# A change to a kernel

A Trainium2 kernel in raw Bass. Each change is traced through the code before it is run; then its result is given, and at the end why.

## The inputs

From the reference program:

~~~python
kernel_name = 'mk_gnn_preln_d2_gnn_r8_0da2e2'
~~~

The reference program's inputs, by name, type and shape:

~~~text
x: float32 [12500, 32]
src: int32 [200000]
dst: int32 [200000]
edge_attr_3: float32 [200000, 3]
L0_gnn_stn1_w: float32 [125, 1, 64]
L0_gnn_stn1_b: float32 [64]
L0_gnn_stn2_w: float32 [125, 64, 64]
L0_gnn_stn2_b: float32 [64]
L0_gnn_stn3_w: float32 [64, 64]
L0_gnn_stn3_b: float32 [64]
L0_gnn_stn4_w: float32 [64, 3]
L0_gnn_stn4_b: float32 [3]
L0_gnn_conv_w: float32 [125, 32, 32]
L0_gnn_conv_b: float32 [32]
L1_gnn_W_gat: float32 [32, 128]
L1_gnn_attn_l: float32 [4, 32]
L1_gnn_attn_r: float32 [4, 32]
L1_gnn_W_ih: float32 [96, 128]
L1_gnn_W_hh: float32 [96, 32]
L1_gnn_b_ih: float32 [96]
L1_gnn_b_hh: float32 [96]
~~~

## The kernel

This version passes the check below. Parts that the changes do not touch are left out, as marked.

~~~python
from contextlib import ExitStack
import concourse.bass as bass
from concourse import mybir
F32 = mybir.dt.float32
BF16 = mybir.dt.bfloat16
I32 = mybir.dt.int32
U32 = mybir.dt.uint32
ALU = mybir.AluOpType
ACT = mybir.ActivationFunctionType
X = mybir.AxisListType.X
P = 128
N = 12500
E = 200000
NB = -(-N // P)
NP = NB * P
NT = 1568
EP = P * NT
LAST = E - (P - 1) * NT
G = 8
NG = NT // G
WN = 4
NW = P // WN
NQ = NW // G
SPREADS = 4
ROW = 8
EPS = 1e-5
FEAT = 32
HID = 64
K = 125
HEADS = 4
BIG = 1e30
BT = 18
BANKS = 4
KEEP = 20
BROWS = BT * P
PARTS = (slice(0, 112), slice(112, P - 1))
TAIL = BROWS
SLOPE = 0.2
KNOTS = (1.0, -3.0, 2.0, -2.0)
PIECE = 112
PIECES = NT // PIECE
GW = FEAT + HEADS
RUN = 40
BLANK = 14
AT_RING = 4
AT_SLOT = 8
AT_TURNS = NT // (AT_RING * AT_SLOT)
AT_TURN_BITS = (AT_RING * AT_SLOT * P).bit_length() - 1
RING = 4
SET = 7
GW2 = NW // 2
SLOT_OF = (4, 4)
RWORDS = HID + KEEP
def bc(ap, shape):
    return ap.to_broadcast(shape)
class Chain:
    def __init__(self, eng, sem):
        self.eng, self.sem, self.n = eng, sem, 0
    def __call__(self, ins):
        self.n += 1
        ins.then_inc(self.sem, 1)
        self.eng.wait_ge(self.sem, self.n)
def allocators(nc, ctx):
    def sb(name, shape, dt=F32):
        return ctx.enter_context(nc.sbuf_tensor(name, shape, dt))
    def ps(name, shape, dt=F32):
        return ctx.enter_context(nc.psum_tensor(name, shape, dt))
    def sem(name):
        return ctx.enter_context(nc.semaphore(name))
    return sb, ps, sem
# ... lines 71 to 74 left out
        def _(pool):
            pool.iota(c.ramp_i[:, :], pattern=[[1, P]], base=0, channel_multiplier=0).then_inc(ready, 1)
            pool.iota(c.part_i[:, :], pattern=[[0, 1]], base=0, channel_multiplier=1).then_inc(ready, 1)
# ... lines 78 to 106 left out
    shape = [P, NB, FEAT]
# ... lines 108 to 119 left out
def node_view(dram, f):
    return dram.rearrange("(b p) f -> p b f", p=P)
# ... lines 122 to 154 left out
        def _(act):
            act.wait_ge(var_ready, 1)
            act.activation(stat[:, 2, :], stat[:, 1, :], ACT.Sqrt).then_inc(std_ready, 1)
# ... lines 158 to 183 left out
def count_and_prefix(nc, c, d, sem):
# ... lines 185 to 189 left out
    with nc.Block() as block, ExitStack() as ctx:
        sb, ps, _ = allocators(nc, ctx)
        lo_hot, hi_hot = sb("cnt_lo", [P, 2, G, P], BF16), sb("cnt_hi", [P, 2, G, NB], BF16)
        last_lo, last_hi = sb("cnt_last_lo", [P, PIECES, P], BF16), sb("cnt_last_hi", [P, PIECES, NB], BF16)
        piece, piece_at = sb("cnt_piece", [P, NB, PIECE], I32), sb("cnt_piece_at", [P, NB], U32)
# ... lines 195 to 215 left out
        def _(dve):
# ... lines 217 to 225 left out
            def prefix(k, cnt):
                chain(dve.tensor_copy(tot_sb[:, k, :], total[:, k * P:k * P + NB]))
                chain(dve.tensor_tensor_scan(c.scan[:, :], bc(c.ones[:, 0:1], [P, NB]), tot_sb[:, k, :], 0.0,
                                             ALU.mult, ALU.add))
                chain(dve.tensor_tensor(c.scan[:, :], c.scan[:, :], tot_sb[:, k, :], ALU.subtract))
                chain(dve.tensor_tensor(c.base[:, k, :], c.scan[:, :], within[:, k * P:k * P + NB], ALU.add))
# ... lines 232 to 237 left out
            with dve.Fori(0, NG // 2) as i:
                for u in range(2):
                    dve.wait_ge(free, i * 2 + u + 1)
                    at = bass.ds((i * 2 + u) * G, G)
                    dve.tensor_tensor(lo_hot[:, u, :, :], bc(c.ramp_bf[:, :].unsqueeze(1), [P, G, P]),
                                      bc(c.src_lo[:, at].unsqueeze(2), [P, G, P]), ALU.is_equal).then_inc(made, 1)
                    dve.tensor_tensor(hi_hot[:, u, :, :], bc(c.ramp_bf[:, 0:NB].unsqueeze(1), [P, G, NB]),
                                      bc(c.src_hi[:, at].unsqueeze(2), [P, G, NB]), ALU.is_equal).then_inc(made, 1)
            dve.wait_ge(counted, 3)
            chain(dve.tensor_copy(c.deg[:, :], count[0][:, 0:NB]))
            dve.sem_inc(pe_ready, 1)
            dve.wait_ge(fetched, NB * 16)
            for k in range(0, NB, SET):
                at = slice(k, k + SET)
                chain(dve.tensor_tensor(below[:, :, :], piece[:, at, :], bc(node_i[:, at].unsqueeze(2), [P, SET, PIECE]),
                                        ALU.is_lt))
                chain(dve.tensor_reduce(lower[:, at], below[:, :, :], X, ALU.add))
            chain(dve.scalar_tensor_tensor(start[:, 0:NB], c.base[:, 1, :], float(PIECE), lower[:, :], ALU.mult, ALU.add))
            chain(dve.memset(start[:, NB:NB + 1], float(EP)))
# ... lines 257 to 310 left out
            chain(dve.tensor_reduce(fullest[:, 1:2], over[:, :], X, ALU.add))
            chain(dve.tensor_copy(c.block_passes[:, 0:1], fullest[:, 1:2]))
            dve.wait_ge(act_c, 1)
            last = N // WN
            chain(dve.tensor_tensor(fill[:, 0:last], starts[:, 1:last + 1], starts[:, 0:last], ALU.subtract))
            chain(dve.tensor_reduce(fullest[:, 0:1], fill[:, 0:last], X, ALU.max))
            chain(dve.tensor_scalar(fullest[:, 1:2], fullest[:, 0:1], float(P - 1), float(P), ALU.add, ALU.max))
            chain(dve.tensor_copy(full_i[:, :], fullest[:, 1:2]))
            chain(dve.tensor_scalar(c.pass_count[:, 0:1], full_i[:, :], 7, None, ALU.logical_shift_right))
        @block.gpsimd
        def _(pool):
            pool.wait_ge(placed, 1)
            for b in range(NB):
                pool.indirect_dma_start(
                    out=piece[:, b, :], out_offset=None, in_=d.dst_key,
                    in_offset=bass.IndirectOffsetOnAxis(ap=piece_at[:, b:b + 1], axis=0)).then_inc(fetched, 16)
        @block.tensor
        def _(pe):
            pe.wait_ge(last_made, 2)
            for j in range(PIECES):
                last = pe.matmul(count[1][:, 0:NB], last_lo[:, j, :], last_hi[:, j, :], start=(j == 0),
                                 stop=(j == PIECES - 1))
            last.then_inc(counted, 1)
            pe.matmul(count[0][:, 0:NB], c.zeros[:, 0:P], c.zeros[:, 0:NB], start=True, stop=False).then_inc(free, 2)
            pe.wait_ge(pe_ready, 1)
            def sums(k, cnt):
                pe.matmul(total[:, k * P:k * P + NB], c.ones[:, :], cnt, start=True, stop=True)
                pe.matmul(within[:, k * P:k * P + NB], c.after[:, :], cnt, start=True, stop=True).then_inc(counted, 1)
            sums(1, c.base[:, 1, :])
            with pe.Fori(0, NG // 2) as i:
                for u in range(2):
                    pe.wait_ge(made, i * 4 + u * 2 + 2)
                    for j in range(G):
                        last = pe.matmul(count[0][:, 0:NB], lo_hot[:, u, j, :], hi_hot[:, u, j, :],
                                         start=False, stop=False, skip_group_check=True)
                    last.then_inc(free, 1)
            pe.matmul(count[0][:, 0:NB], c.zeros[:, 0:P], c.zeros[:, 0:NB], start=False, stop=True).then_inc(counted, 1)
            pe.wait_ge(pe_ready, 2)
            sums(0, c.deg[:, :])
            pe.wait_ge(pe_ready, 3)
            pe.transpose(turned[0:NB, 0:P], c.base[:, 0, :], c.ident[:, :])
            pe.matmul(after_ps[:, 0:NB], follow[:, :], start[:, 0:NB], start=True, stop=False)
            pe.matmul(after_ps[:, 0:NB], corner[:, :], start[:, 1:NB + 1], start=False, stop=True).then_inc(counted, 1)
            pe.wait_ge(pe_ready, 4)
            pe.transpose(turned[0:1, 2 * P:3 * P], most[:, :], c.ident[:, :]).then_inc(counted, 1)
        @block.sync
        def _(sp):
            sp.wait_ge(off_made, 1)
            sp.dma_start(d.off[0].rearrange("(b w) -> b w", w=NW), off[:, :]).then_inc(stored, 16)
            sp.wait_ge(stored, 16)
            sp.dma_start(starts[0:1, :], d.off[0].rearrange("(a w) -> a w", a=1)).then_inc(stored, 16)
            sp.wait_ge(stored, 32)
            sp.sem_inc(act_c, 1)
def sort_edges(nc, c, d, sem):
    hots_made = sem("rk_hots_made")
    turned = sem("rk_turned")
    lo_ready = sem("rk_lo_ready")
    cols_made = sem("rk_cols_made")
    rows_made = sem("rk_rows_made")
    looked = sem("rk_looked")
    updated = sem("rk_updated")
    table_ready = sem("rk_table_ready")
    sums = sem("rk_sums")
    place_made = sem("rk_place_made")
    rec_ready = sem("rk_rec_ready")
    scattered = c.scattered
    pool_turn = sem("rk_pool_turn")
    tail_made = sem("rk_tail_made")
    earlier_made = sem("rk_earlier_made")
    blank_made, blank_stored = sem("rk_blank_made"), sem("rk_blank_stored")
    with nc.Block() as block, ExitStack() as ctx:
        sb, ps, _ = allocators(nc, ctx)
        lo_hot, hi_hot = sb("rk_lo", [P, 2, G, P], BF16), sb("rk_hi", [P, 2, G, NB], BF16)
        lo_t = sb("rk_lo_t", [P, 2, G, P])
        table = sb("rk_table", [P, 2, NB])
        junk, junk_l = sb("rk_junk", [P, 2, G // 2, 3, P], BF16), sb("rk_junk_l", [P, 2, G, NB], BF16)
        earlier = sb("rk_earlier", [P, 2, P])
        in_tile, before = sb("rk_in_tile", [P, 2, G]), sb("rk_before", [P, 2, G])
        place = sb("rk_place", [P, 2, G], U32)
        rec = sb("rk_rec", [P, 2, G, ROW])
        cols = sb("rk_cols", [P, 2, G])
        tail = sb("rk_tail", [P, 2, TAIL // P // 2 * ROW])
        blank = sb("rk_blank", [P, BLANK, GW])
        lo_ps = ps("rk_lo_ps", [P, G, P], BF16)
        rows = ps("rk_rows_ps", [P, 2, G, P])
        look = ps("rk_look_ps", [P, 2, 512])
        run = ps("rk_run_ps", [P, 512])
        @block.vector
        def _(dve):
            def hots(g, u):
                at = bass.ds(g * G, G)
                dve.tensor_tensor(lo_hot[:, u, :, :], bc(c.ramp_bf[:, :].unsqueeze(1), [P, G, P]),
                                  bc(c.src_lo[:, at].unsqueeze(2), [P, G, P]), ALU.is_equal).then_inc(hots_made, 1)
                dve.tensor_tensor(hi_hot[:, u, :, :], bc(c.ramp_bf[:, 0:NB].unsqueeze(1), [P, G, NB]),
                                  bc(c.src_hi[:, at].unsqueeze(2), [P, G, NB]), ALU.is_equal).then_inc(hots_made, 1)
            dve.memset(tail[:, :, :], -1.0).then_inc(tail_made, 1)
            dve.memset(blank[:, :, :], 0.0).then_inc(blank_made, 1)
            dve.memset(earlier[:, 0, :], 1.0).then_inc(earlier_made, 1)
            dve.tensor_copy(earlier[:, 1, :], c.before[:, :]).then_inc(earlier_made, 1)
            dve.wait_ge(earlier_made, 2)
            dve.sem_inc(sums, 4)
            dve.sem_inc(place_made, 2)
            hots(0, 0)
            with dve.Fori(0, NG // 2) as i:
                for u in range(2):
                    g = i * 2 + u
                    dve.wait_ge(updated, g * (G // 2) + 1)
                    hots(g + 1, 1 - u)
                    dve.wait_ge(rows_made, g + 1)
                    dve.wait_ge(place_made, g + 1)
                    for j in range(G):
                        odd = j % 2
                        dve.scalar_tensor_tensor(
                            junk[:, u, j // 2, odd:2 * odd + 1, :], rows[:, u, j - odd:j + 1, :],
                            c.src[:, bass.ds(g * G + j, 1)], earlier[:, 1 - odd:2, :], ALU.is_equal, ALU.mult,
                            accum_out=in_tile[:, u, j:j + 1]).then_inc(sums, 1)
                        dve.wait_ge(looked, g * G + j + 1)
                        dve.tensor_tensor_reduce(junk_l[:, u, j, :], look[:, j % 2, 0:NB], hi_hot[:, u, j, :], 1.0, 0.0,
                                                 ALU.mult, ALU.add, before[:, u, j:j + 1]).then_inc(sums, 1)
                    dve.wait_ge(sums, (g + 1) * 2 * G + 4)
                    dve.wait_ge(scattered[u], i * (16 * G) + 16)
                    dve.tensor_tensor(place[:, u, :], in_tile[:, u, :], before[:, u, :], ALU.add)\
                        .then_inc(place_made, 1)
        @block.sync
        def _(sp):
            rows_v = d.rows4[0:EP, :].rearrange("(k p t) w -> k p (t w)", p=P, t=BLANK)
            sp.wait_ge(blank_made, 1)
            with sp.Fori(0, NT // BLANK) as k:
                sp.dma_start(rows_v[bass.ds(k, 1), :, :].rearrange("k p w -> (k p) w"),
                             blank[:, :, :].rearrange("p t w -> p (t w)")).then_inc(blank_stored, 16)
            sp.dma_start(d.rows4[EP:EP + P, :], blank[:, 0, :]).then_inc(blank_stored, 16)
            sp.dma_start(d.rows[EP:EP + P, :], blank[:, :, :].rearrange("p t w -> p (t w)")[:, 0:RWORDS])\
                .then_inc(blank_stored, 16)
            sp.wait_ge(blank_stored, (NT // BLANK + 2) * 16)
        @block.tensor
        def _(pe):
            def turn(g, u):
                pe.wait_ge(hots_made, g * 2 + 2)
                if not (isinstance(g, int) and g == 0):
                    pe.wait_ge(lo_ready, g * 4)
                for j in range(G):
                    last = pe.transpose(lo_ps[:, j, :], lo_hot[:, u, j, :], c.ident_bf[:, :])
                last.then_inc(turned, 1)
            def rows_of(g, u, k):
                if k == 0:
                    pe.wait_ge(cols_made, g + 1)
                for j in (2 * k, 2 * k + 1):
                    last = pe.matmul(rows[:, u, j, :], bc(cols[:, u, j:j + 1], [P, P]), c.ident[:, :],
                                     start=True, stop=True)
                if k == G // 2 - 1:
                    last.then_inc(rows_made, 1)
            pe.matmul(run[:, 0:NB], c.ident[:, :], c.base[:, 0, :], start=True, stop=True).then_inc(updated, 1)
            turn(0, 0)
            for k in range(G // 2):
                rows_of(0, 0, k)
            with pe.Fori(0, NG // 2) as i:
                for u in range(2):
                    g = i * 2 + u
                    for k in range(G // 2):
                        pe.wait_ge(lo_ready, g * 4 + k + 1)
                        pe.wait_ge(table_ready, g * (G // 2) + k + 1)
                        for j in (2 * k, 2 * k + 1):
                            last = pe.matmul(run[:, 0:NB], lo_hot[:, u, j, :], hi_hot[:, u, j, :],
                                             start=False, stop=True, skip_group_check=True)
                        last.then_inc(updated, 1)
                        for j in (2 * k, 2 * k + 1):
                            pe.wait_ge(sums, g * 2 * G + 2 * j + 2)
                            pe.matmul(look[:, j % 2, 0:NB], lo_t[:, u, j, :], table[:, k % 2, :],
                                      start=True, stop=True).then_inc(looked, 1)
                        if k == 1:
                            turn(g + 1, 1 - u)
                        rows_of(g + 1, 1 - u, k)
        @block.scalar
        def _(act):
            def take_cols(g, u):
                act.activation(cols[:, u, :], c.src[:, bass.ds(g * G, G)], ACT.Copy).then_inc(cols_made, 1)
            def take_lo(u, q):
                act.activation(lo_t[:, u, 2 * q:2 * q + 2, :], lo_ps[:, 2 * q:2 * q + 2, :], ACT.Copy)\
                    .then_inc(lo_ready, 1)
            take_cols(0, 0)
            act.wait_ge(updated, 1)
            act.activation(table[:, 0, :], run[:, 0:NB], ACT.Copy).then_inc(table_ready, 1)
            act.wait_ge(turned, 1)
            for q in range(4):
                take_lo(0, q)
            with act.Fori(0, NG // 2) as i:
                for u in range(2):
                    g = i * 2 + u
                    act.wait_ge(rows_made, g + 1)
                    take_cols(g + 1, 1 - u)
                    act.wait_ge(scattered[u], i * (16 * G) + 16)
                    act.activation(rec[:, u, :, :], c.rec[:, bass.ds(g * G, G), :], ACT.Copy).then_inc(rec_ready, 1)
                    for k in range(G // 2):
                        act.wait_ge(updated, g * (G // 2) + k + 2)
                        act.activation(table[:, (k + 1) % 2, :], run[:, 0:NB], ACT.Copy).then_inc(table_ready, 1)
                        if k == 2:
                            act.wait_ge(turned, g + 2)
                        if k >= 2:
                            take_lo(1 - u, 2 * k - 4)
                            take_lo(1 - u, 2 * k - 3)
        @block.gpsimd
        def _(pool):
            pool.wait_ge(tail_made, 1)
            for u in range(2):
                at = EP + u * (TAIL // 2)
                pool.dma_start(d.rec[at:at + TAIL // 2, :].rearrange("(p t) w -> p (t w)", p=P), tail[:, u, :])\
                    .then_inc(scattered[u], 16)
            with pool.Fori(0, NG // 2) as i:
                for u in range(2):
                    g = i * 2 + u
                    pool.wait_ge(place_made, g + 3)
                    pool.wait_ge(rec_ready, g + 1)
                    pool.sem_inc(pool_turn, 1)
                    for j in range(G):
                        pool.indirect_dma_start(
                            out=d.rec, out_offset=bass.IndirectOffsetOnAxis(ap=place[:, u, j:j + 1], axis=0),
                            in_=rec[:, u, j, :], in_offset=None).then_inc(scattered[u], 16)
            for u in range(2):
                pool.wait_ge(scattered[u], (NG // 2) * 16 * G + 16)
def block_loop(eng, passes, body, before=None, end=None):
    n = eng.value_load(passes, min_val=1, max_val=EP // BROWS + 1)
    with eng.Fori(0, n) as o:
        if before is not None:
            before(o)
        with eng.Fori(0, NB // 2) as h:
            for u in range(2):
                body(h * 2 + u, o * (NB // 2) + h, u)
        if end is not None:
            end(o)
class Offsets:
    def __init__(self, sb, sem, name, first, n, count):
        self.first, self.count = first, count
        self.now = sb(f"{name}_off_now", [1, n], I32)
        self.ready = sem(f"{name}_off_ready")
        self.taken = sem(f"{name}_off_taken")
    def load(self, sp):
        sp.dma_start(self.now[0:1, :], self.first).then_inc(self.ready, 16)
    def next_pass(self, sp, o):
        sp.wait_ge(self.ready, o + 16)
        sp.sem_inc(self.taken, 1)
    def step(self, dve, o):
        dve.wait_ge(self.ready, o + 16)
        dve.tensor_scalar(self.now[:, :], self.now[:, :], float(self.count), float(EP), ALU.add, ALU.min)\
            .then_inc(self.ready, 1)
        dve.wait_ge(self.ready, o + 17)
        dve.sem_inc(self.taken, 1)
def hat_sides(act, c, pos, hat, sides, bend, bent, count, ready):
    for j, knot, scale in ((0, 0, -4.0), (4, 1, 4.0)):
        act.activation(hat[:, :, :, j], pos, ACT.Relu, bias=c.knots[:, knot:knot + 1], scale=scale)
    for k, knot, scale in ((0, 2, -4.0), (1, 3, 4.0)):
        act.activation(sides[:, :, :, k], pos, ACT.Relu, bias=c.knots[:, knot:knot + 1], scale=scale)
    act.activation(bend, pos, ACT.Abs, bias=c.knots[:, 3:4], scale=4.0).then_inc(bent, 1)
    act.wait_ge(bent, count)
    act.activation(hat[:, :, :, 2], bend, ACT.Relu, bias=c.knots[:, 0:1], scale=-1.0).then_inc(ready, 1)
def conv_of_ones(nc, c, d, sem, conv_out):
    loaded = [sem(f"c1_loaded{u}") for u in range(2)]
    weight_loaded = sem("c1_weight")
    seq = sem("c1_seq")
    mark_made = sem("c1_mark_made")
    basis_made = sem("c1_basis_made")
    summed = sem("c1_summed")
    sums_taken = sem("c1_sums_taken")
    mixed = sem("c1_mixed")
    added = sem("c1_added")
    cleared = sem("c1_cleared")
    copied = sem("c1_copied")
    kept = sem("c1_kept")
    indexed = sem("c1_indexed")
# ... lines 579 to 582 left out
    with nc.Block() as block, ExitStack() as ctx:
# ... lines 584 to 591 left out
        mark = sb("c1_mark", [P, 2, BT, P])
        sums = sb("c1_sums", [K, 2, P])
        wsb = sb("c1_w", [K, HID])
        offsets = Offsets(sb, sem, "c1", c.block_start[0:1, 0, :], NB, BROWS)
# ... lines 596 to 598 left out
        def _(sp):
            offsets.load(sp)
            sp.dma_start(wsb[:, :], d.stn1_w.rearrange("k i o -> k (i o)")).then_inc(weight_loaded, 16)
            def next_pass(o):
                offsets.next_pass(sp, o)
            def body(b, pair, u):
                sp.wait_ge(summed, pair * 2 + u + 1)
                sp.wait_ge(copied, (pair * 2 + u) * 2 + 2)
                off = sp.value_load(offsets.now[0:1, bass.ds(b, 1)], min_val=0, max_val=EP)
                sp.dma_start(rin[:, u, :, :], d.rec[bass.ds(off, BROWS), :].rearrange("(p t) w -> p t w", t=BT))\
                    .then_inc(loaded[u], 16)
            block_loop(sp, c.block_passes[:, 0:1], body, before=next_pass)
# ... lines 611 to 619 left out
                def after_step(n):
                    dve.wait_ge(seq, item * steps + n)
                def make_mark(t):
                    w = slice(t, t + half)
                    dve.tensor_tensor(mark[:, u, w, :], bc(rel[:, w].unsqueeze(2), [P, half, P]),
                                      bc(c.ramp[:, :].unsqueeze(1), [P, half, P]), ALU.is_equal).then_inc(mark_made, 1)
                def make_basis(t):
                    w = slice(t, t + half)
                    dve.tensor_tensor(basis[:, u, w, :, :],
                                      bc(plane[:, u, w, :, :].rearrange("p t a b -> p t (a b)").unsqueeze(3),
                                         [P, half, 25, 5]),
                                      bc(hat[:, u, w, 2, :].unsqueeze(2), [P, half, 25, 5]), ALU.mult)\
                        .then_inc(basis_made, 1)
# ... lines 633 to 651 left out
            def next_pass(o):
                dve.wait_ge(kept, o * (NB * 16) + (NB * 16 + 32))
                offsets.step(dve, o)
            block_loop(dve, c.block_passes[:, 0:1], body, end=next_pass)
        @block.tensor
        def _(pe):
            pe.wait_ge(weight_loaded, 16)
            pe.matmul(back[0][0:1, 0:1], c.zeros[:, 0:1], c.zeros[:, 0:1], start=True, stop=True).then_inc(summed, 2)
            def mix(b, item, u):
                pe.wait_ge(added, item + 1)
                pe.matmul(back[u][:, 0:HID], c.ident[:, :],
                          conv_out[:, bass.ds(b, 1), :].rearrange("p b o -> p (b o)"), start=True, stop=False)
                pe.wait_ge(sums_taken, item + 3)
                pe.matmul(back[u][:, 0:HID], sums[:, u, :], wsb[:, :], start=False, stop=True).then_inc(mixed, 1)
            def body(b, pair, u):
                item = pair * 2 + u
# ... lines 668 to 680 left out
        def _(act):
# ... lines 682 to 687 left out
            def take(b, item, u):
                act.wait_ge(mixed, item + 1)
                act.activation(conv_out[:, bass.ds(b, 1), :].rearrange("p b o -> p (b o)"), back[u][:, 0:HID], ACT.Copy)\
                    .then_inc(added, 1)
            def prepare(b, pair, u):
                item = pair * 2 + u
                act.wait_ge(loaded[u], pair * 16 + 16)
                act.wait_ge(kept, item * 16 + 16)
                act.activation(keep[:, u, :, 0:1], rin[:, u, :, 0:1], ACT.Copy).then_inc(copied, 1)
                act.activation(keep[:, u, :, 1:4], rin[:, u, :, 2:5], ACT.Copy).then_inc(copied, 1)
                hat_sides(act, c, rin[:, u, :, 2:5], hat[:, u, :, :, :], sides[:, u, :, :, :], bend[:, u, :, :], bent,
                          item + 1, sides_made)
            def store(b, pair, u):
                item = pair * 2 + u
                act.wait_ge(copied, item * 2 + 6)
                act.wait_ge(hats_made, item * 2 + 2)
                act.wait_ge(kept, item * 16 + 32)
                act.sem_inc(act_turn, 1)
                off = act.value_load(offsets.now[0:1, bass.ds(b, 1)], min_val=0, max_val=EP)
                act.dma_start(d.rows[bass.ds(off, BROWS), HID:HID + KEEP].rearrange("(p t) w -> p t w", t=BT),
                              keep[:, u, :, :]).then_inc(kept, 16)
            def take_sums(item, u):
                act.wait_ge(summed, item + 3)
                act.activation(sums[:, u, :], acc[u][:, 0:P], ACT.Copy).then_inc(sums_taken, 1)
            n = act.value_load(c.block_passes[:, 0:1], min_val=1, max_val=EP // BROWS + 1)
            with act.Fori(0, n) as o:
# ... lines 714 to 730 left out
            act.wait_ge(indexed, 16)
def flow_conv(nc, c, d, sem, name, turn, table, width, feats, outs, weight, conv_out, moved):
    first_word = HID - width
    words = width + (KEEP if moved is None else 4)
# ... lines 735 to 768 left out
    with nc.Block() as block, ExitStack() as ctx:
        sb, ps, _ = allocators(nc, ctx)
        ring = sb(f"{name}_ring", [P, RING, slot, width])
        at = sb(f"{name}_at", [P, 2, RING, slot], U32)
        rin = sb(f"{name}_rin", [P, 2, GW2, words])
        rel = sb(f"{name}_rel", [P, GW2])
# ... lines 775 to 777 left out
        spread = sb(f"{name}_spread_sb", [P, 2, GW2, feats, WN])
        sums = sb(f"{name}_sums", [K, feats, P])
        wsb = sb(f"{name}_w", [K, feats, outs])
        mix_sb = sb(f"{name}_mix_sb", [P, P])
# ... lines 782 to 804 left out
        def _(pool):
            rows_v = d.rows[0:EP, first_word:HID].rearrange("(t p) w -> p t w", p=P)
            def take_places(t, h):
                pool.tensor_copy(at[:, h, :, :].rearrange("p u g -> p (u g)"), c.dst_at[:, bass.ds(t * tiles, tiles)])\
                    .then_inc(at_made, 1)
            def gather_slot(h, u):
                for j in range(slot):
                    pool.indirect_dma_start(
                        out=ring[:, u, j, :], out_offset=None, in_=table,
                        in_offset=bass.IndirectOffsetOnAxis(ap=at[:, h, u, j:j + 1], axis=0)).then_inc(gathered[u], 16)
            def store_slot(t, u):
                pool.wait_ge(gathered[u], t * (16 * slot) + 16 * slot)
                pool.sem_inc(pool_turn, 1)
                pool.dma_start(rows_v[:, bass.ds(t * tiles + u * slot, slot), :], ring[:, u, :, :]).then_inc(stored[u], 16)
            def slot_done(t, u):
                pool.wait_ge(stored[u], t * 16 + 16)
                pool.sem_inc(done, 1)
            def turn_of_slots(t, h, first=False, last=False):
                pool.wait_ge(at_made, t + 1)
                pool.sem_inc(pool_turn, 1)
                for u in range(RING):
                    gather_slot(h, u)
                    if u == 2 and not last:
                        take_places(t + 1, 1 - h)
                    if not (first and u == 0):
                        store_slot(t if u else t - 1, (u - 1) % RING)
                    if not (first and u < 2):
                        slot_done(t if u >= 2 else t - 1, (u - 2) % RING)
# ... lines 833 to 844 left out
        def _(sp):
# ... lines 846 to 853 left out
            def load_windows(o, b):
# ... lines 855 to 857 left out
                for q in range(2):
                    sp.wait_ge(spread_made, (o * NB + b) * (2 * pieces) + (q + 1) * pieces)
                    for half in range(2):
                        _, offs = nc.values_load_multi_w_load_instructions(
                            offsets.now[0:1, bass.ds(b * NW + (q * 2 + half) * G, G)], engines=(sp.engine,),
                            min_val=0, max_val=EP,
                            skip_runtime_bounds_check_because="prefix sums of EP counts, kept under EP by a pass's step")
                        for w in range(G):
                            sp.dma_start(rin[:, q, half * G + w, :],
# ... lines 867 to 883 left out
        def _(dve):
# ... lines 885 to 889 left out
            if moved is None:
# ... lines 891 to 893 left out
                dve.tensor_scalar(b3_neg[:, :], b3[:, :], -1.0, None, ALU.mult).then_inc(b_neg, 1)
            def follow(k, item, at):
                if moved is not None:
                    return
                if at == (0, 3):
                    dve.wait_ge(added, item + 2)
                    dve.scalar_tensor_tensor(v1[:, :], conv_out[:, bass.ds(k, 1), :].rearrange("p b o -> p (b o)"),
                                             c.rdeg[:, bass.ds(k, 1)], bias2[:, :], ALU.mult, ALU.add).then_inc(b_scaled, 1)
                elif at == (1, 1):
                    dve.wait_ge(b_lifted, item * 2 + 2)
                    dve.wait_ge(b_turned, item + 1)
                    dve.scalar_tensor_tensor(hid2[:, :], over1[:, :], -1.0, fall1[:, :], ALU.add, ALU.add)\
                        .then_inc(b_hidden, 1)
                elif at == (1, 7):
                    dve.wait_ge(b_opened, item * 2 + 3)
                    dve.wait_ge(b_moved, item + 1)
# ... lines 910 to 913 left out
                def after_step(n):
                    dve.wait_ge(seq, m * steps + n)
                def make_spread(*ks):
                    for k in ks:
                        w = slice(k * 2, k * 2 + 2)
                        dve.tensor_tensor(spread[:, q, w, :, :], bc(mark[:, q, w, :].unsqueeze(2), [P, 2, feats, WN]),
                                          bc(rin[:, q, w, 0:feats].unsqueeze(3), [P, 2, feats, WN]), ALU.mult)\
                            .then_inc(spread_made, 1)
                        dve.wait_ge(spread_made, (m + 2) * pieces + k + 1)
                        if not (isinstance(b, int) and b == 0):
                            follow(b - 1, item - 1, (q, k))
                def make_mark():
                    dve.tensor_tensor(mark[:, q, :, :], bc(rel[:, :].unsqueeze(2), [P, GW2, WN]),
                                      c.window_ramp[:, 2 * q:2 * q + 2, :, :].rearrange("p a g r -> p (a g) r"),
                                      ALU.is_equal).then_inc(seq, 1)
                def make_plane(h):
                    dve.tensor_tensor(plane[:, q, :, :, :], bc(h[:, :, 0, :].unsqueeze(3), [P, GW2, 5, 5]),
                                      bc(h[:, :, 1, :].unsqueeze(2), [P, GW2, 5, 5]), ALU.mult).then_inc(seq, 1)
                def make_basis(h):
                    for w in (slice(0, G), slice(G, GW2)):
                        dve.tensor_tensor(basis[:, q, w, :, :],
                                          bc(plane[:, q, w, :, :].rearrange("p g a b -> p g (a b)").unsqueeze(3),
                                             [P, G, 25, 5]),
                                          bc(h[:, w, 2, :].unsqueeze(2), [P, G, 25, 5]), ALU.mult)\
                            .then_inc(basis_made, 1)
                        if w.start == 0:
                            dve.wait_ge(basis_made, m * 2 + 1)
# ... lines 941 to 999 left out
        def _(pe):
            pe.sem_inc(summed, 2 * pieces)
            pe.wait_ge(weight_loaded, 16)
            def follow(item, k, at):
                if moved is not None:
                    return
                if at == (1, 2):
                    pe.wait_ge(b_hidden, item + 1)
                    pe.wait_ge(b_copied, item + 1)
                    pe.sem_inc(b_pe_turn, 1)
                    pe.transpose(turn_ps[0:HID, 0:P], hid2[:, :], c.ident[:, :]).then_inc(b_turned, 1)
                elif at == (1, 4):
                    pe.wait_ge(b_copied, item + 2)
                    pe.wait_ge(b_opened, item * 2 + 1)
                    pe.sem_inc(b_pe_turn, 1)
                    pe.matmul(deep_ps[0:HID, 0:P], w3[:, :], hid2_t[:, :], start=True, stop=True).then_inc(b_mixed, 1)
                elif at == (2, 0):
                    pe.wait_ge(b_deep, item + 1)
                    pe.wait_ge(b_rowed, item * 3 + 1)
# ... lines 1019 to 1041 left out
            def after(b, item):
                pe.wait_ge(taken, (item + 1) * (2 * pieces) + BANKS)
                each = feats // strips
                for i in range(each):
                    for k in range(strips):
                        f = k * each + i
                        last = pe.matmul(mix[k * outs:(k + 1) * outs, 0:P], wsb[:, f, :], sums[:, f, :],
                                         start=(i == 0), stop=(i == each - 1))
                last.then_inc(mixed, 1)
# ... lines 1051 to 1069 left out
        def _(act):
            act.sem_inc(taken, BANKS)
            def follow(k, item, at):
                if moved is not None:
                    return
                if at == (0, 5):
                    act.wait_ge(b_scaled, item + 1)
                    act.activation(under1[:, :], v1[:, :], ACT.Relu, scale=-1.0).then_inc(b_bent, 1)
                    act.activation(over1[:, :], v1[:, :], ACT.Relu).then_inc(b_lifted, 1)
                    act.wait_ge(b_bent, item + 1)
                    act.activation(fall1[:, :], under1[:, :], ACT.Exp, scale=-1.0).then_inc(b_lifted, 1)
                elif at == (1, 2):
                    act.wait_ge(b_turned, item + 2)
                    act.activation(hid2_t[:, :], turn_ps[0:HID, 0:P], ACT.Copy).then_inc(b_copied, 1)
                elif at == (1, 4):
                    act.wait_ge(b_mixed, item + 1)
                    act.activation(under2[:, :], deep_ps[0:HID, 0:P], ACT.Relu, bias=b3_neg[:, 0:1], scale=-1.0)\
# ... lines 1087 to 1089 left out
                    act.activation(fall2[:, :], under2[:, :], ACT.Exp, scale=-1.0).then_inc(b_opened, 1)
                elif at == (2, 0):
                    act.wait_ge(b_stored, item * 32 + 32)
                    act.activation(row[:, 0:FEAT], c.h[:, bass.ds(k, 1), :].rearrange("p b f -> p (b f)"), ACT.Copy)\
# ... lines 1094 to 1109 left out
            with act.Fori(0, n) as o:
                def take_sums(b, q):
                    item = o * NB + b
                    for pp in range(q * pieces, (q + 1) * pieces):
                        act.wait_ge(summed, item * (2 * pieces) + 2 * pieces + pp + 1)
                        act.activation(
                            sums[:, :, pp * 2 * WN:(pp + 1) * 2 * WN].rearrange("p f (k n) -> p k f n", n=WN),
                            acc[pp % BANKS][:, 0:pair].rearrange("p (k f n) -> p k f n", k=2, n=WN), ACT.Copy)\
                            .then_inc(taken, 1)
                        if not (isinstance(b, int) and b == 0):
                            follow(b - 1, item - 1, (q, pp - q * pieces))
                def take_block(b):
                    item = o * NB + b
                    act.wait_ge(mixed, item + 1)
                    act.activation(mix_sb[0:strips * outs, :], mix[0:strips * outs, 0:P], ACT.Copy)\
                        .then_inc(mixed_taken, 1)
                    act.wait_ge(turned, item + 1)
                    act.activation(conv_out[:, bass.ds(b, 1), :].rearrange("p b o -> p (b o)"), back[:, 0:outs],
                                   ACT.Copy).then_inc(added, 1)
                def make_sides(b, q):
                    if moved is not None:
                        m = (o * NB + b) * 2 + q
                        act.wait_ge(placed, m + 1)
                        hat_sides(act, c, pos[:, q, :, :], hat[:, q, :, :, :], sides[:, q, :, :, :], bend[:, :, :], bent,
                                  m + 1, sides_made)
                def block_of(b):
                    make_sides(b, 1)
                    take_sums(b, 0)
                    if not (isinstance(b, int) and b == NB - 1):
                        make_sides(b + 1, 0)
                    take_sums(b, 1)
                    take_block(b)
                    if not (isinstance(b, int) and b == 0):
                        follow(b - 1, o * NB + b - 1, (2, 0))
# ... lines 1144 to 1153 left out
def broadcast_row(row, n):
    return bc(row.rearrange("(a n) -> a n", a=1), [P, n])
def elu(dve, chain, act_turn, act_done, turn, v, low):
    chain(dve.tensor_scalar(low, v, 0.0, None, ALU.min))
    dve.sem_inc(act_turn, 1)
    dve.wait_ge(act_done, turn)
    chain(dve.scalar_tensor_tensor(v, v, 0.0, low, ALU.max, ALU.add))
    chain(dve.tensor_scalar(v, v, -1.0, None, ALU.add))
def conv_to_hidden(nc, c, d, sem, name, hid, bias_dram, table):
    loaded, chain_sem = sem(f"{name}_loaded"), sem(f"{name}_chain")
    low_ready, exp_ready, stored, made = (sem(f"{name}_{x}") for x in ("low", "exp", "stored", "made"))
    with nc.Block() as block, ExitStack() as ctx:
# ... lines 1166 to 1169 left out
        def _(sp):
            sp.dma_start(bias[:, :], broadcast_row(bias_dram, HID)).then_inc(loaded, 16)
            if table is not None:
                sp.wait_ge(made, 1)
                sp.dma_start(node_view(table, HID), hid).then_inc(stored, 16)
                sp.wait_ge(stored, 16)
        @block.scalar
        def _(act):
            act.wait_ge(low_ready, 1)
            act.activation(low[:, :, :], low[:, :, :], ACT.Exp).then_inc(exp_ready, 1)
        @block.vector
        def _(dve):
            chain = Chain(dve, chain_sem)
            chain(dve.tensor_scalar(c.rdeg[:, :], c.deg[:, :], 1.0, None, ALU.max))
            chain(dve.reciprocal(c.rdeg[:, :], c.rdeg[:, :]))
            chain(dve.tensor_tensor(hid, hid, bc(c.rdeg[:, :].unsqueeze(2), [P, NB, HID]), ALU.mult))
            dve.wait_ge(loaded, 16)
            chain(dve.tensor_tensor(hid, hid, bc(bias[:, :].unsqueeze(1), [P, NB, HID]), ALU.add))
            elu(dve, chain, low_ready, exp_ready, 1, hid, low[:, :, :])
            dve.sem_inc(made, 1)
def second_norm(nc, c, d, sem):
# ... lines 1191 to 1195 left out
    with nc.Block() as block, ExitStack() as ctx:
# ... lines 1197 to 1203 left out
        h_t = sb("n2_ht", [FEAT, cols])
        table = sb("n2_table", [P, NB, GW])
        turned_ps, score_ps = ps("n2_tp", [FEAT, 1024]), ps("n2_sp", [P, 512])
        @block.sync
        def _(sp):
            sp.dma_start(bias[:, :], broadcast_row(d.conv_b, FEAT)).then_inc(loaded, 16)
            sp.dma_start(wg[:, :], d.W_gat).then_inc(loaded, 16)
            for k, a in enumerate((d.attn_l, d.attn_r)):
                sp.dma_start(attn[:, k, :], bc(a.rearrange("(a h) f -> a (h f)", a=1), [FEAT, HEADS * FEAT]))\
                    .then_inc(loaded, 16)
            sp.wait_ge(made, 1)
            sp.dma_start(node_view(d.gat_table, GW), table[:, :, :]).then_inc(stored, 16)
            sp.wait_ge(stored, 16)
        @block.scalar
        def _(act):
            act.wait_ge(var_ready, 1)
            act.activation(stat[:, 2, :], stat[:, 1, :], ACT.Sqrt).then_inc(std_ready, 1)
            for s in range(NB // SET):
                act.wait_ge(turned, s + 1)
                if s:
                    act.wait_ge(scored, s)
                act.activation(h_t[:, :], turned_ps[:, 0:cols], ACT.Copy).then_inc(copied, 1)
# ... lines 1226 to 1242 left out
        def _(dve):
# ... lines 1244 to 1255 left out
            dve.sem_inc(normed, 1)
            chain(dve.tensor_copy(table[:, :, 0:FEAT], c.h[:, :, :]))
            for s in range(NB // SET):
                dve.wait_ge(scored, s + 1)
                chain(dve.tensor_copy(c.elr[:, s * SET:(s + 1) * SET, :],
                                      score_ps[:, 0:8 * SET].rearrange("p (j k) -> p j k", k=8)))
                dve.sem_inc(scored_taken, 1)
            chain(dve.tensor_copy(table[:, :, FEAT:GW], c.elr[:, :, 0:HEADS]))
            dve.sem_inc(made, 1)
def attention_flow(nc, c, d, sem, out):
# ... lines 1266 to 1280 left out
    HALF = NB // 2
    full = (N // P) * P
    with nc.Block() as block, ExitStack() as ctx:
# ... lines 1284 to 1296 left out
        prod = sb("at_prod", [P, 2, RUN + 1, HEADS, FEAT])
        sums = sb("at_sums", [P, 2, P])
        wih, whh = sb("gr_wih", [H3, P]), sb("gr_whh", [H3, FEAT])
        wih_t, whh_t = sb("gr_wih_t", [P, P]), sb("gr_whh_t", [FEAT + 1, P])
        bias = sb("gr_bias", [FEAT + 1, 2, H3])
        wg, wg_t, both = sb("gr_wg", [P, P]), sb("gr_wg_t", [P, P]), sb("gr_both", [P, P])
# ... lines 1303 to 1311 left out
        def _(sp):
            key_v = d.src_key[0:EP, :].rearrange("(s p j) w -> s p (j w)", p=P, j=AT_SLOT)
            rows_v = d.rows4[0:EP, :].rearrange("(s p j) w -> s p (j w)", p=P, j=AT_SLOT)
            def load_places(s, u):
                sp.dma_start(place[:, u, :].bitcast(F32), key_v[bass.ds(s, 1), :, :].rearrange("s p j -> (s p) j"))\
                    .then_inc(placed[u], 16)
# ... lines 1318 to 1325 left out
            for h in range(HEADS):
                at = slice(h * FEAT, (h + 1) * FEAT)
                sp.dma_start(wg[at, at], d.W_gat[:, at]).then_inc(wg_loaded, 16)
            n = sp.value_load(c.run_passes[0:1, 0:1], min_val=1, max_val=EP // RUN + 1)
            with sp.Fori(0, n) as o:
# ... lines 1331 to 1356 left out
            def gather_turn(o, t):
                for u in range(AT_RING):
                    pool.wait_ge(placed[u], (o * AT_TURNS + t) * 16 + 16)
                    pool.wait_ge(stored[u], (o * AT_TURNS + t) * 16 + 16)
                    pool.sem_inc(pool_turn, 1)
                    for j in range(AT_SLOT):
                        pool.indirect_dma_start(
                            out=ring[:, u, j, :], out_offset=None, in_=d.gat_table,
                            in_offset=bass.IndirectOffsetOnAxis(ap=place[:, u, j:j + 1], axis=0)).then_inc(gathered[u], 16)
# ... lines 1366 to 1406 left out
        def _(dve):
# ... lines 1408 to 1474 left out
            def body(b, item, v):
                def after_step(k):
                    dve.wait_ge(seq, item * steps + k)
# ... lines 1478 to 1520 left out
                dve.wait_ge(added, item + (NB - 1))
                dve.tensor_reduce(sums[:, v, :], prod[:, v, :, :, :].rearrange("p s h f -> p (h f) s"), X, ALU.add)\
                    .then_inc(summed, 1)
            n = dve.value_load(c.run_passes[0:1, 0:1], min_val=1, max_val=EP // RUN + 1)
# ... lines 1525 to 1527 left out
                def attend(i):
                    for v in range(2):
                        dve.wait_ge(run_loaded[v], i * 16 + 16)
                    dve.tensor_copy(run_at[:, :], runs[:, bass.ds(i * 2 + 2, 2)]).then_inc(run_at_made, 1)
                    for v in range(2):
                        body(i * 2 + v, o * NB + i * 2 + v, v)
# ... lines 1534 to 1549 left out
        def _(act):
            act.sem_inc(added, NB)
            def weigh(item, v):
                act.wait_ge(exp_ready, item * 2 + 2)
                act.activation(weight[:, v, :, :], weight[:, v, :, :], ACT.Exp).then_inc(exp_done, 1)
            def take(b, item, v):
                act.wait_ge(summed, item + 3)
                act.activation(c.acc[:, bass.ds(b, 1), 0:P].rearrange("p b f -> p (b f)"), sums[:, v, :], ACT.Copy)\
                    .then_inc(added, 1)
            def lift(item):
                act.wait_ge(turned, item + 2)
                act.activation(x_t[:, :, :].rearrange("p v n -> p (v n)"), x_ps[:, 0:2 * P], ACT.Copy)
                act.activation(h_t[0:FEAT, :, :].rearrange("p v n -> p (v n)"), h_ps[:, 0:2 * P], ACT.Copy).then_inc(copied, 1)
            def open_gates(item):
                act.wait_ge(mixed, item + 1)
                act.activation(rz[:, :, :], g_ps[:, :, 0:2 * FEAT], ACT.Sigmoid).then_inc(opened, 1)
                act.wait_ge(shaped, item + 1)
                act.activation(cand[:, :, :], cand[:, :, :], ACT.Tanh).then_inc(curved, 1)
                act.wait_ge(least, item * 4 + 2)
                act.activation(decay[:, :, :], low[:, :, :], ACT.Exp).then_inc(decayed, 1)
# ... lines 1570 to 1615 left out
def gnn(nc, ins, out):
# ... lines 1617 to 1623 left out
    def dram(name, shape, dt=F32):
        return nc.dram_tensor(name, shape, dt).ap()
# ... lines 1626 to 1631 left out
    with ExitStack() as top:
# ... lines 1633 to 1638 left out
        def phase(build, *args):
            own = []
            def phase_sem(name):
                own.append(nc.alloc_semaphore(name=name))
                return own[-1]
            build(nc, c, d, phase_sem, *args)
            nc.all_engine_barrier()
            nc.clear_and_free_semaphores(own)
            nc.all_engine_barrier()
# ... lines 1648 to 1650 left out
        c.ident, c.before, c.after = sb("ident", [P, P]), sb("before", [P, P]), sb("after", [P, P])
# ... lines 1652 to 1688 left out
def kernel(**inputs):
# ... lines 1690 to 1694 left out
    for name, value in inputs.items():
        a = np.ascontiguousarray(value)
        arrays[f"in_{name}"] = a
        ins[name] = nc.dram_tensor(f"in_{name}", a.shape, mybir.dt.from_np(a.dtype), kind="ExternalInput").ap()
    out = nc.dram_tensor("out", (N, FEAT), F32, kind="ExternalOutput").ap()
# ... lines 1700 to 1703 left out
~~~

## The check

Each version is built for the chip and then run in the instruction-level simulator with its race detector on. The run must end, and the outputs must be finite and agree with the reference within bounds. A version can fail by a data race, a semaphore race, a deadlock, NaN or inf, wrong values, a read of memory that it has not written, or a refusal by the build. The simulator fills memory that was never written with NaN and refuses most reads of bytes that still belong to an earlier tile.

## Change 1, to the kernel above

~~~diff
--- before.py
+++ after.py
@@ -408,7 +408,7 @@
             dve.memset(earlier[:, 0, :], 1.0).then_inc(earlier_made, 1)
             dve.tensor_copy(earlier[:, 1, :], c.before[:, :]).then_inc(earlier_made, 1)
             dve.wait_ge(earlier_made, 2)
-            dve.sem_inc(sums, 4)
+            dve.sem_inc(sums, 6)
             dve.sem_inc(place_made, 2)
             hots(0, 0)
             with dve.Fori(0, NG // 2) as i:
@@ -424,10 +424,10 @@
                             junk[:, u, j // 2, odd:2 * odd + 1, :], rows[:, u, j - odd:j + 1, :],
                             c.src[:, bass.ds(g * G + j, 1)], earlier[:, 1 - odd:2, :], ALU.is_equal, ALU.mult,
                             accum_out=in_tile[:, u, j:j + 1]).then_inc(sums, 1)
-                        dve.wait_ge(looked, g * G + j + 1)
-                        dve.tensor_tensor_reduce(junk_l[:, u, j, :], look[:, j % 2, 0:NB], hi_hot[:, u, j, :], 1.0, 0.0,
+                        dve.wait_ge(looked, g * G + j - odd + 2)
+                        dve.tensor_tensor_reduce(junk_l[:, u, j, :], look[:, j // 2 % 2, odd * P:odd * P + NB], hi_hot[:, u, j, :], 1.0, 0.0,
                                                  ALU.mult, ALU.add, before[:, u, j:j + 1]).then_inc(sums, 1)
-                    dve.wait_ge(sums, (g + 1) * 2 * G + 4)
+                    dve.wait_ge(sums, (g + 1) * 2 * G + 6)
                     dve.wait_ge(scattered[u], i * (16 * G) + 16)
                     dve.tensor_tensor(place[:, u, :], in_tile[:, u, :], before[:, u, :], ALU.add)\
                         .then_inc(place_made, 1)
@@ -473,9 +473,10 @@
                             last = pe.matmul(run[:, 0:NB], lo_hot[:, u, j, :], hi_hot[:, u, j, :],
                                              start=False, stop=True, skip_group_check=True)
                         last.then_inc(updated, 1)
+                        pe.wait_ge(sums, g * 2 * G + 4 * k + 2)
                         for j in (2 * k, 2 * k + 1):
-                            pe.wait_ge(sums, g * 2 * G + 2 * j + 2)
-                            pe.matmul(look[:, j % 2, 0:NB], lo_t[:, u, j, :], table[:, k % 2, :],
+                            at = j % 2 * P
+                            pe.matmul(look[:, k % 2, at:at + NB], lo_t[:, u, j, :], table[:, k % 2, :],
                                       start=True, stop=True).then_inc(looked, 1)
                         if k == 1:
                             turn(g + 1, 1 - u)
~~~

### Trace

1. The diff, hunk by hunk, all in `sort_edges`.
- Hunk 1: the DVE pre-increment of `sums` goes from 4 to 6.
- Hunk 2: the DVE wait on `looked` becomes `g*G + j - odd + 2`. The read of `look` becomes bank `j // 2 % 2`, columns `odd*P : odd*P+NB`. The end-of-group wait on `sums` goes from +4 to +6.
- Hunk 3: PE waits once per pair k, `sums >= g*16 + 4k + 2`. The pair writes bank `k % 2` of `look` at columns 0 and 128.

2. Constants and shapes. G=8, NB=98, NG=196, so i runs 0..97. `look` is [P, 2, 512] fp32, two banks of 2 KiB. Columns 0:98 and 128:226 are disjoint and inside one bank. No allocation changes. The DVE instruction keeps one PSUM input (`look`) and one SBUF input (`hi_hot`).

3. Two matmuls with `start=True` in one bank: does the second spoil the first? The Trainium skill, "PSUM — Partial Sum Buffer", states that such a matmul clears the written-bits of the bank and leaves the data readable. Both matmuls are `start=True, stop=True`, and nothing accumulates in `look`. Column 0:98 keeps its values after the write at 128:226. Both use the full 128 rows, so no second row tile is involved.

4. Index agreement. PE writes j at bank `k % 2` with k = j//2 and column `j % 2 * P`. DVE reads `j // 2 % 2`, parsed as (j//2)%2, and column `odd*P`. For j=5: PE has k=2, bank 0, column 128; DVE has bank 0, column 128. For j=6: bank 1, column 0 on both sides. The operands `lo_t[:, u, j, :]` and `table[:, k % 2, :]` are as before, so the values are the same.

5. Read after write on `look`. `looked` rises by one per look matmul; after pair k of group g it is 8g+2k+2. The DVE wait for j=2k and j=2k+1 is 8g+2k+2 in both cases. For g=0: 2,2,4,4,6,6,8,8. For g=195, j=7: 1560+6+2=1568, the total 196·8. Both reads start after both writes of the bank are complete, so a read at column 0 does not meet the write at column 128. Only PE increments `looked`, and the Trainium skill, "TensorE: Matmul & The Clock Gate", states that matmuls finish in program order.

6. Write after read on `look`. DVE increments `sums` twice per j, the `scalar_tensor_tensor` first and the `tensor_tensor_reduce` second. With c increments landed, `sums` = 6+c. Pair K=4g+k reuses the bank of pair K−2, whose four increments are numbers 4(K−2)+1 .. 4K−4. PE waits for 4K+2, that is c ≥ 4K−4, exactly through the last read of pair K−2.
- K=0 waits 2 and K=1 waits 6; both are met by the pre-increment, on banks not yet used.
- K=2 waits 10, c=4: reads j=0,1 of bank 0.
- K=4 (g=1, k=0) waits 18, c=12: pair 2, bank 0.
- K=783 waits 3134, c=3128=4·782: pair 781, bank 1, the same parity.

7. Can other increments meet that count? Increment 4K−3 is the `scalar_tensor_tensor` of pair K−1, inside a group with no wait between it and the last read of pair K−2. The passing code has the same shape: its wait 2J+2 over base 4 needs c=2J−2, the read of J−2, followed inside a group by an unguarded `scalar_tensor_tensor`. What the count rests on is one incrementing engine with an in-order queue; the PSUM page of step 3 gives the VectorE queue as strict FIFO and engine-attached increments as firing at completion. Completion order inside VectorE is not spelled out there, so this stays a small open risk that the change does not enlarge. The pre-increment is a sequencer step issued before any of those instructions. One new point is the K=1 wait of 6, and the single `sem_inc(sums, 6)` meets it.

8. Concurrent banks. While PE writes pair K in bank K%2, DVE may read pair K−1 in the other bank. It cannot read pair K before `looked` reaches 2K+2. PE cannot write pair K+1 until pair K−1 is read. No bank has two engines at once.

9. End-of-group wait. After group g, c=16(g+1), so `sums` = 16(g+1)+6, matching the new constant; g=195 gives 3142. The `place` add still follows every `in_tile` and `before` write.

10. Do the PE waits on `sums` guard anything else? The buffer `rows` is the candidate. `rows_of(g+1, 1-u, k)` overwrites `rows[:, 1-u, 2k:2k+2, :]`, which DVE read in group g−1 at j=2k and 2k+1. `rows` is [P,2,8,128] fp32, four j per bank, so bank A holds j 0..3 and bank B holds j 4..7 of a slot.
- Before the change, k=0 had waited for c ≥ 16g+2+2−4 = 16g, all of group g−1.
- Now k=0 has c ≥ 16g−4, which covers group g−1 through j=5. It writes j=0,1 in bank A, whose readers j=0..3 are done. Readers j=6,7 may still run, in bank B.
- k=1 has c ≥ 16g, all of group g−1, before it writes j=2,3. k=2 and k=3 write bank B later still.
- g=0: slot 1 has no earlier reader.
The weaker wait is enough, provided `rows` starts on a bank boundary. The tensors before it and after it are whole banks: `lo_ps` 2048 B, `rows` 8192 B, `look` 4096 B, `run` 2048 B, total 16384 B, all of PSUM, which leaves no room for an offset.

11. `hi_hot` and `lo_hot`. `hots(g+1, 1-u)` overwrites the slot read by DVE in group g−1; the wait `sums >= 16g+6` closed those reads. PE's `run` reads of that slot are covered by `updated >= 4g+1`, and its transposes precede them on PE. Neither depends on the changed PE wait.

12. `table` and `lo_t`. ACT overwrites `table[:, (k+1)%2]` after `updated` from pair K, whose `run` matmuls come after the look matmuls of pair K−1 on PE. That order is untouched. `take_lo(1-u, ·)` follows `turned >= g+2`, issued after the looks of group g−1. `cols` is guarded by `rows_made`, also unchanged.

13. Deadlock. DVE at pair K needs PE's looks of pair K, which need DVE through pair K−2. DVE at group g start needs `updated >= 4g+1` and `rows_made >= g+1`, both from PE in group g−1, whose last `sums` wait is c ≥ 16(g−1)+8, inside DVE's group g−1. PE's `turn(g+1)` at k=1 needs `hots_made >= 2g+4`, issued at the start of DVE group g, before any `looked` wait of that group. PE's waits on ACT depend on `rows_made`, `updated`, `turned` and `scattered`; the last needs `place` of group g−2. Every dependency points backwards.

14. Weighing. No fault was found on the printed lines. The riskiest new access is the PE write of both halves of a `look` bank against DVE reads of that bank. It is closed by `pe.wait_ge(sums, g * 2 * G + 4 * k + 2)` over base 6 on one side and by `dve.wait_ge(looked, g * G + j - odd + 2)` on the other. The next riskiest is the k=0 write of `rows` bank A, which the same `sums` wait covers. The forecast is a pass.

Verdict before the run: it passes the check (chance of passing: 88 in 100).

### Result

The version passed the check. It also gave the right result on a Trainium2 chip.

## Why change 1 passed

A near version failed with a data race:

~~~text
PsumBankConflict: PSUM bank conflict (core 0): DVE READ(rk_look_ps) and the earlier PE WRITE(rk_look_ps) both use PSUM bank 5, partitions 0-31, and nothing orders them: the earlier instruction is PE instruction #1613 and engine DVE is only synchronized with PE instructions through #1612.
Prior Instruction I-1212 :  PE Matmult out=[dt.float32@rk_look_ps_set+128:[[1024, 128], [1, 98]]] in=[dt.float32@rk_table_set:[[196, 128], [1, 98]], dt.float32@rk_lo_t_set+128:[[2048, 128], [1, 128]]] start_tensor_calc=True stop_tensor_calc=True tile_size=(128, 128) tile_position=(0, 0)  update:S[rk_looked]++1
[cut]
~~~

From that version to this one:

~~~diff
--- before.py
+++ after.py
@@ -425,5 +425,5 @@
                             c.src[:, bass.ds(g * G + j, 1)], earlier[:, 1 - odd:2, :], ALU.is_equal, ALU.mult,
                             accum_out=in_tile[:, u, j:j + 1]).then_inc(sums, 1)
-                        dve.wait_ge(looked, g * G + j + 1)
+                        dve.wait_ge(looked, g * G + j - odd + 2)
                         dve.tensor_tensor_reduce(junk_l[:, u, j, :], look[:, j // 2 % 2, odd * P:odd * P + NB], hi_hot[:, u, j, :], 1.0, 0.0,
                                                  ALU.mult, ALU.add, before[:, u, j:j + 1]).then_inc(sums, 1)
~~~

The change puts both look matmuls of a pair into one PSUM bank, `look[:, k % 2, at:at + NB]`, at columns 0 and 128. The deciding rule comes from the Trainium skill, "PSUM — Partial Sum Buffer": two engines collide on a bank and quadrant even at different addresses. The message applies the same rule.

The line that holds is `dve.wait_ge(looked, g * G + j - odd + 2)`. Both j of pair k wait for 8g+2k+2, that is for both writes.

The near version kept `g * G + j + 1`. For j=0 that is 8g+1, so DVE may read columns 0:98 while PE writes columns 128:226. I-1212 writes `rk_look_ps_set+128` from `rk_lo_t_set+128` and `rk_table_set` at offset 0, which is u=0, j=1. DVE is synchronized through #1612 and not #1613, one matmul short. The reader is likely j=0; the quoted part does not name it.

In the original kernel the same wait was enough, because `look[:, j % 2, 0:NB]` sent the next matmul to the other bank.

In the other direction, `pe.wait_ge(sums, g * 2 * G + 4 * k + 2)` over the base of 6 holds pair K until 4K−4 increments have landed, through the last read of pair K−2 in that bank.

The trace in hindsight. Step 5 decided it: both reads of a pair wait for both writes, which is the wait the near version lacked. The counts of steps 6, 9, 10 and 13 recount correctly (3134, 3142, 16g−4, 16(g−1)+8).

Step 10 inferred bank alignment from the 16384 B total. Bank 5 for `rk_look_ps` in the message fits `lo_ps` at bank 0 and `rows` at banks 1 to 4.

Step 7 left VectorE completion order open. The race detector accepted the count and the chip gave the right result, which does not establish that order in general.

To carry over. When a change packs two matmul outputs into one PSUM bank and quadrant, check that the reader of either part waits for both writes, or that the write it does not wait for itself waits for that read, and that the next writer of that bank waits for both reads. Recount any pre-increment against the new waits for the first and last trips.
